# A change to a kernel

A Trainium2 kernel in raw Bass. Each change is traced through the code before it is run; then its result is given, and at the end why.

## The inputs

From the reference program:

~~~python
kernel_name = 'mk_pixart_resid_d1_seqx_r8_bc4d80'
~~~

The reference program's inputs, by name, type and shape:

~~~text
x: float32 [16, 128, 128]
ctx_1024: float32 [16, 128, 128]
cond_1024: float32 [16, 128]
L0_xcond_fusion_W: float32 [128, 256]
L0_xcond_fusion_b: float32 [128]
L0_xcond_ln_gamma: float32 [128]
L0_xcond_ln_beta: float32 [128]
L0_ffn_Wq: float32 [128, 128]
L0_ffn_bq: float32 [128]
L0_ffn_Wk: float32 [128, 128]
L0_ffn_bk: float32 [128]
L0_ffn_Wv: float32 [128, 128]
L0_ffn_bv: float32 [128]
L0_ffn_Wo: float32 [128, 128]
L0_ffn_bo: float32 [128]
L0_ffn_router_w: float32 [128, 1]
L0_ffn_router_b: float32 [1]
L0_ffn_W1: float32 [4, 128, 512]
L0_ffn_b1: float32 [4, 512]
L0_ffn_W2: float32 [4, 512, 128]
L0_ffn_b2: float32 [4, 128]
L0_ffn_ln1_g: float32 [128]
L0_ffn_ln1_b: float32 [128]
L0_ffn_ln2_g: float32 [128]
L0_ffn_ln2_b: float32 [128]
~~~

## The kernel

This version passes the check below. Parts that the changes do not touch are left out, as marked.

~~~python
from contextlib import ExitStack
import concourse.bass as bass
from concourse import mybir
F32 = mybir.dt.float32
BF16 = mybir.dt.bfloat16
F32R = mybir.dt.float32r
I32 = mybir.dt.int32
U32 = mybir.dt.uint32
ALU = mybir.AluOpType
ACT = mybir.ActivationFunctionType
AX = mybir.AxisListType
P = 128
CHUNK = 512
TPC = CHUNK // P
LAYERS = 4
NHEAD = 16
HD = P // NHEAD
NE = 4
DFF = 512
FC = DFF // P
EPS = 1e-5
CLAMP_LO, CLAMP_HI = 1e-8, 1.0 - 1e-8
RSQRT_MAGIC = float(0x5F1FFF77)
RSQRT_STEPS = ((0.7038757896311395, 1.6818510386049268), (0.50000015752812, 1.5000004725843))
VPITCH = 2048 + 128
# ... lines 26 to 32 stand in the diff
    B, S, D = x.shape
    NT = B
    NG = NT // TPC
    assert (S, D) == (P, P) and NT % TPC == 0
    SCALE = float(HD) ** -0.5
    with ExitStack() as stack:
        def sb(name, shape, dt=F32):
            return stack.enter_context(nc.sbuf_tensor(name, shape, dt))
        def sem(name):
            return stack.enter_context(nc.semaphore(name))
        bank = [stack.enter_context(nc.psum_tensor(f"bank{i}", [P, 512], F32)) for i in range(8)]
# ... lines 44 to 48 left out
        quad_mask = sb("quad_mask", [P, 4])
        sel_k = sb("sel_k", [P, 4, 6, 32], F32R)
        sel_q = sb("sel_q", [P, 4, 5, 32], F32R)
        ctx_rows = sb("ctx_rows", [P, LAYERS, P])
        gate_wT = sb("gate_wT", [P, LAYERS, P + 1])
# ... lines 54 to 59 left out
        w1_hi, w1_lo = (sb(n, [P, NE, DFF], F32R) for n in ("w1_hi", "w1_lo"))
        w2_s = sb("w2_s", [P, NE, FC, P])
        rb_bc = sb("rb_bc", [P, 1])
        bv_bc, bo_bc, g2_bc, b2ln_bc = (sb(n, [P, P]) for n in ("bv_bc", "bo_bc", "g2_bc", "b2ln_bc"))
        b2_blk = sb("b2_blk", [TPC * NE, TPC, P])
# ... lines 65 to 68 left out
        with nc.sbuf_tensor("work", [P, NHEAD, CHUNK], F32) as work:
            pass
        q_m = sb("q_m", [P, NHEAD, CHUNK], F32R)
# ... lines 72 to 97 left out
        w1_in = probs[:, 0, :, :].rearrange("p (e a) q -> p e (a q)", e=NE)
# ... lines 99 to 108 left out
        mask = sb("mask", [P, TPC, NE])
        maskT = fw_rows[0:TPC * NE, 0, :]
# ... lines 111 to 116 left out
        w_cur u_ready gated decay s_ready rows_ready coef n_dve n_act cols_ready h_ready dve1
        fus_p fus_s fusT_p x1_r xn_r xnT_p xnT_s q_p q_hi_r q_lo_r k_p k_hi_r k_lo_r v_p v_r
        ks_p ks_act ks_dve qs_p qm_act qm_dve xnb_r
        sc_p mx_r mneg_r diag_r st_p exp_r pv_p sums_r att_r wo_p r1_r xh1_r xh1T_p xaT_s xa_hi_r xa_lo_r key_p mask_r
        maskT_p maskT_s b2_p hid_p relu_r y_p ym_r acc0_r acc_r xh2_r fin_pool o_r dve2""".split()
# ... lines 122 to 127 left out
        def chunk_of(k):
            c = (k % STEPS) // 2
# ... lines 130 to 139 left out
        def wait(eng, name, value):
            if not isinstance(value, int) or value > 0:
                eng.wait_ge(s[name], value)
        def token_stats(dve, ch, src, slot, first=0, between=None):
            for i in range(TPC):
                last = dve.bn_stats(st[:, slot, first + i, :], src(i))
# ... lines 146 to 149 left out
        class Coefficients:
            LINKS = 12
            def __init__(self, dve, ch, slot, n, at=0):
                self.dve, self.ch, self.i = dve, ch, at
# ... lines 154 to 157 left out
            def next(self, links=1):
                for _ in range(links):
                    ins = self.link(self.i)
# ... lines 161 to 167 left out
            def link(self, i):
                dve = self.dve
                even_m, even_v, odd_m, odd_v = self.mean_var
                msum, mdif, m2, v, y, w = self.tmp
                dve.wait_ge(self.ch.sm, self.ch.base + self.before)
                if i == 0:
                    dve.tensor_tensor(msum, even_m, odd_m, ALU.add)
                    dve.tensor_tensor(mdif, even_m, odd_m, ALU.subtract)
                    return dve.scalar_tensor_tensor(out=m2, in0=even_v, scalar=P * EPS, in1=odd_v,
                                                    op0=ALU.add, op1=ALU.add)
                if i == 1:
                    return dve.scalar_tensor_tensor(out=w, in0=mdif, scalar=0.25, in1=mdif,
                                                    op0=ALU.mult, op1=ALU.mult)
                if i == 2:
                    return dve.scalar_tensor_tensor(out=v, in0=m2, scalar=1.0 / P, in1=w,
                                                    op0=ALU.mult, op1=ALU.add)
                if i == 3:
                    return dve.tensor_scalar(w.bitcast(U32), v.bitcast(U32), 1, None, ALU.logical_shift_right)
                if i == 4:
                    return dve.tensor_scalar(y.bitcast(I32), w.bitcast(I32), -1.0, RSQRT_MAGIC,
                                             ALU.mult, ALU.add)
                if i < 11:
                    step, j = divmod(i - 5, 3)
                    half, one_and_half = RSQRT_STEPS[step]
                    if j == 0:
                        return dve.scalar_tensor_tensor(out=w, in0=y, scalar=-half, in1=y,
                                                        op0=ALU.mult, op1=ALU.mult)
                    if j == 1:
                        return dve.tensor_tensor(w, w, v, ALU.mult)
                    return dve.scalar_tensor_tensor(out=self.rstd if step else y, in0=w, scalar=one_and_half,
                                                    in1=y, op0=ALU.add, op1=ALU.mult)
                return dve.scalar_tensor_tensor(out=self.nmr, in0=msum, scalar=-0.5, in1=self.rstd,
                                                op0=ALU.mult, op1=ALU.mult)
        def normalise(dve, dst, src, slot, first=0, between=None):
            for i in range(TPC):
                last = dve.tensor_scalar(dst(i), src(i), co[:, slot, 0, first + i:first + i + 1],
                                         co[:, slot, 1, first + i:first + i + 1], ALU.mult, ALU.add)
# ... lines 205 to 207 left out
        def u_bank(k, layer0):
            return bank[(k // 2) % 2 if layer0 else k % 2]
# ... lines 210 to 215 left out
        def _(sp):
            xr = x.rearrange("b s d -> s b d")
            r = 0
            for v in (cond[0:LAYERS, :], ln_gamma, ln_beta, fusion_b, bq, bk, ln1_g, ln1_b,
                      b1.rearrange("e (c d) -> (e c) d", d=P)):
                v2 = v if len(v.shape) == 2 else v.rearrange("(o d) -> o d", o=1)
                if r == 0:
                    sp.dma_start(x_rows[:, 0:TPC, :], xr[:, 0:TPC, :]).then_inc(x_in[0], 16)
                    sp.dma_start(ctx_rows[:, :, :], ctx_w[0:LAYERS].rearrange("l h i -> h l i")).then_inc(s["ctx_in"], 16)
# ... lines 225 to 235 left out
            for t in range(TPC):
                sp.dma_start(b2_blk[NE * t:NE * t + NE, t, :], b2).then_inc(s["b2_in"], 16)
            sp.dma_start(w1_in, w1.rearrange("e d f -> d e f")).then_inc(s["w1_in"], 16)
            for e in range(NE):
# ... lines 240 to 246 left out
        def _(pool):
# ... lines 248 to 260 left out
            def decay(l, k, dirs=1):
                n, i = l * STEPS + k, k % 4
                wait(pool, "gated", n + dirs)
# ... lines 264 to 270 left out
            for k in range(0, STEPS, 2):
                decay(0, k, dirs=2)
            with pool.Fori(1, LAYERS) as l:
                for k in range(STEPS):
# ... lines 275 to 282 left out
            for e in range(NE):
                pool.tensor_scalar(w1_hi[:, e, :], w1_in[:, e, :], 1.0, 1.0, ALU.mult, ALU.mult).then_inc(s["w1_split"], 1)
            for e in range(NE):
                pool.wait_ge(s["w1_split"], NE + e)
# ... lines 287 to 294 left out
            def add_expert(g, e):
                pool.wait_ge(s["ym_r"], NE * g + e + 1)
                if e == 1:
                    pool.wait_ge(s["acc0_r"], g + 1)
                else:
                    pool.wait_ge(s["acc_r"], (NE - 1) * g + e - 1)
# ... lines 301 to 341 left out
            for e in range(1, NE - 1):
# ... lines 343 to 345 left out
        def _(pe):
            def turn(dst, src, n=P):
                return pe.transpose(dst, src, ident[0:n, 0:n])
            pe.wait_ge(s["ident_done"], 4)
            pe.wait_ge(s["ctx_in"], 16)
            for l in range(LAYERS):
# ... lines 352 to 360 left out
            def gate_in(l, k, layer0=False):
                n = l * STEPS + k
                if layer0:
                    wait(pe, "gated", n - 2)
# ... lines 365 to 370 left out
                wait(pe, "gated", n - 1)
                wait(pe, "h_ready", n - STEPS + 1)
                pe.matmul(u_bank(k, False)[:, :], gate_cur[:, 0:P], h[k % 2][:, chunk_of(k)],
                          start=True, stop=True).then_inc(s["u_ready"], 1)
            def to_rows(l, k):
                n, m = l * STEPS + k, l * (STEPS // 2) + k // 2
                if isinstance(l, int) and l == 0 and k < 4:
                    pe.wait_ge(s["x_cols"], k + 1)
                wait(pe, "s_ready", n + 1)
                wait(pe, "n_dve" if k % 2 == 0 else "n_act", m - 1)
                src = h[k % 2][:, chunk_of(k)]
                for t in range(TPC):
                    dst = rows_bank(k)[:, t * P:(t + 1) * P]
                    pe.matmul(dst, s_buf[:, k % 4, t * P:(t + 1) * P], ident[:, :], is_transpose=True,
                              start=True, stop=False)
                    last = pe.matmul(dst, src[:, t * P:(t + 1) * P], ident[:, :], is_transpose=True,
                                     start=False, stop=True)
                last.then_inc(s["rows_ready"], 1)
            def to_cols(l, k):
                n, m = l * STEPS + k, l * (STEPS // 2) + k // 2
                wait(pe, "n_dve" if k % 2 == 0 else "n_act", m + 1)
                wait(pe, "h_ready", n - 1)
                for t in range(TPC):
                    last = turn(cols_bank(k)[:, t * P:(t + 1) * P], n_buf[:, k % 4, t, :])
                last.then_inc(s["cols_ready"], 1)
# ... lines 396 to 398 left out
            def window(l, j, first=0, last=PAIRS, gates=True, layer0=False):
                if first <= j - 2 < last:
                    to_rows(l, 2 * j - 3)
                if gates:
                    gate_in(l, 2 * j, layer0)
                    if not layer0:
                        gate_in(l, 2 * j + 1)
                if first <= j - 3 < last:
                    to_cols(l, 2 * j - 6)
                    to_cols(l, 2 * j - 5)
                if first <= j - 1 < last:
                    to_rows(l, 2 * j - 2)
            for j in range(PAIRS):
                window(0, j, layer0=True)
# ... lines 413 to 420 left out
            with pe.Fori(1, LAYERS) as l:
                for j in range(PAIRS):
                    window(l, j, first=-PAIRS)
# ... lines 424 to 427 left out
            def turn_fusion(g, dst=bank[7]):
                pe.wait_ge(s["fus_s"], g + 1)
                for t in range(TPC):
                    last = turn(dst[:, t * P:(t + 1) * P], fus[:, t * P:(t + 1) * P])
                last.then_inc(s["fusT_p"], 1)
# ... lines 433 to 442 left out
            def stack_keys(g):
                pe.wait_ge(s["k_lo_r"], g + 1)
                if isinstance(g, int) and g == 0:
                    pe.wait_ge(s["q_lo_r"], 1)
                wait(pe, "mx_r", NHEAD * g)
                wait(pe, "exp_r", NHEAD * g)
                for j in range(4):
                    for at, src in ((2, k_hi), (0, k_lo)):
                        w = sel_k[:, j, at:at + 4, :].rearrange("p b c -> p (b c)")
                        last = pe.matmul(bank[j][:, :], w, src[:, :], start=(at > 0), stop=(at == 0))
                    last.then_inc(s["ks_p"], 1)
            def stack_queries(g):
# ... lines 455 to 464 stand in the diff
                for t in range(TPC):
# ... lines 466 to 475 stand in the diff
                                     k_st[:, j, t * P:(t + 1) * P], start=True, stop=True)
                last.then_inc(s["sc_p"], 1)
            def shifted_scores(g, t):
                for j in range(4):
                    wait(pe, "exp_r", NHEAD * g + 4 * t + j - 1)
                    dst = bank[2 + j % 2]
                    k_t, q_t = k_st[:, j, t * P:(t + 1) * P], q_m[:, 4 * j:4 * j + 4, t * P:(t + 1) * P]
# ... lines 483 to 508 left out
            def back_to_cols(g, moe):
                pe.wait_ge(s["xh1_r"], g + 1)
                if moe:
                    pe.wait_ge(s["relu_r"], NE * FC * g)
# ... lines 513 to 515 left out
            def router(g):
# ... lines 517 to 520 left out
                wait(pe, "ym_r", NE * g)
# ... lines 522 to 525 left out
            def turn_mask(g):
                pe.wait_ge(s["mask_r"], g + 1)
                turn(bank[5][0:TPC * NE, 0:P], mask[:, :, :].rearrange("p t e -> p (t e)")).then_inc(s["maskT_p"], 1)
# ... lines 529 to 532 left out
            def hidden(g, e, behind=(), flip=0, pieces=range(FC)):
                for c in pieces:
                    if c < 2 and behind:
                        name, value = behind[c]
                        pe.wait_ge(s[name], value)
                    wait(pe, "relu_r", NE * FC * g + FC * e + c - 1)
                    at, dst = slice(c * P, (c + 1) * P), bank[6 + (c + flip) % 2]
                    pe.matmul(dst[:, :], w1_hi[:, e, at], xa_hi[:, :], start=True, stop=False)
                    pe.matmul(dst[:, :], w1_lo[:, e, at], xa_hi[:, :], start=False, stop=False)
                    if e == 0 and c == 0:
                        pe.wait_ge(s["xa_lo_r"], g + 1)
                    pe.matmul(dst[:, :], w1_hi[:, e, at], xa_lo[:, :], start=False, stop=True).then_inc(s["hid_p"], 1)
            def expert_out(g, e, t):
                if t == 0:
                    pe.wait_ge(s["relu_r"], NE * FC * g + FC * (e + 1))
                    if e:
                        pe.wait_ge(s["ym_r"], NE * g + e)
                for c in range(FC):
                    last = pe.matmul(bank[5][:, t * P:(t + 1) * P], hid[:, e % 2, c, t * P:(t + 1) * P],
                                     w2_s[:, e, c, :], start=(c == 0), stop=(c == FC - 1))
                if t == TPC - 1:
                    last.then_inc(s["y_p"], 1)
            def expert(g, e):
                for t in range(TPC):
                    expert_out(g, e, t)
            def group(g, moe=True, more=True):
# ... lines 559 to 562 left out
                if moe:
                    hidden(m, 1, (("v_r", g + 1), ("fus_s", g + 2)) if more else (), flip=more)
                shifted_scores(g, 1)
                weighted_values(g, 0, moe)
                if more:
                    if moe:
                        pe.wait_ge(s["relu_r"], NE * FC * m + 2 * FC)
                    turn_fusion(g + 1)
                if moe:
                    expert(m, 1)
# ... lines 573 to 576 left out
                if moe:
                    hidden(m, 2, (("x1_r", g + 2), ("xnT_s", g + 2)) if more else (), flip=more)
                shifted_scores(g, 3)
                if more:
                    if moe:
                        pe.wait_ge(s["relu_r"], NE * FC * m + 3 * FC)
                    queries_keys(g + 1)
                weighted_values(g, 2, moe)
# ... lines 585 to 609 stand in the diff
                       pieces=range(3))
                if more:
                    score_for_max(g + 1, 0, 0)
                turn_mask(g)
                hidden(g, 0, pieces=(3,))
                if more:
                    score_for_max(g + 1, 0, 1)
                routed_bias(g)
                if not more:
                    hidden(g, 1)
                expert_out(g, 0, 0)
                if more:
                    score_for_max(g + 1, 0, 2)
                expert_out(g, 0, 1)
                if more:
# ... lines 625 to 642 stand in the diff
            stack_queries(0)
            for j in range(4):
                score_for_max(0, 0, j)
            pe.wait_ge(s["h_ready"], LAYERS * STEPS)
            values(0)
            for name, v in (("w1_split", 2 * NE), ("w2_in", 64), ("b2_in", 64), ("rw_in", 16), ("pool_init", 5 + 3 * TPC)):
                pe.wait_ge(s[name], v)
# ... lines 650 to 653 left out
            hidden(NG - 1, 2)
            expert(NG - 1, 1)
            hidden(NG - 1, 3)
            expert(NG - 1, 2)
            expert(NG - 1, 3)
        @block.scalar
        def _(act):
# ... lines 661 to 663 left out
            act.activation(gate_wT[:, :, 0:P], tiles(bank[0][:, :]), ACT.Identity).then_inc(s["prep_cols"], 1)
            act.wait_ge(s["prep_T"], 2)
            act.activation(vec[:, :], bank[1][:, 0:NVEC], ACT.Identity)
            act.activation(gate_wT[:, :, P], bank[1][:, R_COND:R_COND + LAYERS], ACT.Identity).then_inc(s["prep_cols"], 1)
            act.wait_ge(s["prep_cols"], 2)
            def x_cols(c):
                act.wait_ge(s["x_rowsT"], c + 1)
                act.activation(xT[:, c * CHUNK:(c + 1) * CHUNK], rows_bank(c)[:, :], ACT.Identity).then_inc(s["x_cols"], 1)
            def gates(l, k, layer0=False):
                n, i = l * STEPS + k, k % 4
                dirs = 2 if layer0 else 1
                wait(act, "u_ready", n + dirs)
                wait(act, "decay", 2 * (n - 2))
                src = u_bank(k, layer0)[:, :]
                bias = gate_wT[:, 0, P:P + 1] if layer0 else gate_cur[:, P:P + 1]
                act.activation(z_buf[:, i, :], src, ACT.Sigmoid, bias=bias)
                act.activation(t_buf[:, i, :], src, ACT.Tanh, bias=bias).then_inc(s["gated"], dirs)
            def norm(l, k):
                n, m = l * STEPS + k, l * (STEPS // 2) + k // 2
                slot = (k // 2) % 2
                wait(act, "coef", m + 1)
                wait(act, "cols_ready", n - 3)
                for t in range(TPC):
                    last = act.activation(n_buf[:, k % 4, t, :], rows_bank(k)[:, t * P:(t + 1) * P], ACT.Identity,
                                          scale=co[:, slot, 0, TPC + t:TPC + t + 1],
                                          bias=co[:, slot, 1, TPC + t:TPC + t + 1])
                last.then_inc(s["n_act"], 1)
            def affine(l, k):
                wait(act, "cols_ready", l * STEPS + k + 1)
                act.activation(h[k % 2][:, chunk_of(k)], cols_bank(k)[:, :], ACT.Identity,
                               scale=col(R_GAMMA), bias=col(R_BETA)).then_inc(s["h_ready"], 1)
            def window(l, j, first=0, last=PAIRS, gated=True, layer0=False):
                if gated:
                    gates(l, 2 * j, layer0)
                if first <= j - 3 < last:
                    norm(l, 2 * j - 5)
                if gated and not layer0:
                    gates(l, 2 * j + 1)
                if first <= j - 3 < last:
                    affine(l, 2 * j - 6)
                    affine(l, 2 * j - 5)
            x_cols(0)
            for j in range(PAIRS):
                window(0, j, layer0=True)
                for c in ((1, 2), (), (3,), ())[j]:
                    x_cols(c)
                if j == 1:
                    act.wait_ge(s["prep_T"], 3)
                    act.activation(fwT[:, :, :], bank[6][:, 0:2 * P].rearrange("p (a h) -> p a h", a=2),
                                   ACT.Identity).then_inc(s["prep_cols"], 1)
            with act.Fori(1, LAYERS) as l:
                act.wait_ge(s["u_ready"], l * STEPS)
                act.wait_ge(s["gated"], l * STEPS)
                act.activation(gate_cur[:, :], gate_wT[:, bass.ds(l, 1), :].rearrange("p o c -> p (o c)"),
                               ACT.Identity).then_inc(s["w_cur"], 1)
                act.wait_ge(s["w_cur"], l)
                for j in range(PAIRS):
                    window(l, j, first=-PAIRS)
            def fusion(g, src=bank[6]):
                act.wait_ge(s["fus_p"], g + 1)
                act.activation(fus[:, :], src[:, :], ACT.Identity, bias=col(R_FB)).then_inc(s["fus_s"], 1)
            def xn_cols(g, src=bank[6]):
                act.wait_ge(s["xnT_p"], g + 1)
                act.activation(xnT[:, :], src[:, :], ACT.Identity).then_inc(s["xnT_s"], 1)
            def queries_keys(g, q_bank=bank[6], k_bank=bank[7]):
                act.wait_ge(s["k_p"], g + 1)
                act.activation(k_hi[:, :], k_bank[:, :], ACT.Identity, bias=col(R_BK)).then_inc(s["k_hi_r"], 1)
                act.wait_ge(s["q_p"], g + 1)
                act.activation(q_hi[:, :], q_bank[:, :], ACT.Identity, bias=col(R_BQ)).then_inc(s["q_hi_r"], 1)
            def key_stacks(g):
                for j in (0, 2):
# ... lines 735 to 744 stand in the diff
                for j in range(4):
                    act.wait_ge(s["st_p"], NHEAD * g + 4 * t + j + 1)
                    act.activation(probs[:, t % 2, 4 * j:4 * j + 4, :], tiles(bank[2 + j % 2][:, :]), ACT.Exp,
                                   scale=SCALE).then_inc(s["exp_r"], 1)
            def prob_sums(g, t):
                act.wait_ge(s["pv_p"], TPC * g + t + 1)
                act.activation(sums[64:128, :], bank[4][64:128, 0:P], ACT.Identity)
                act.activation(sums[0:64, :], bank[4][0:64, P:2 * P], ACT.Identity).then_inc(s["sums_r"], 1)
            def xa_cols(g):
                act.wait_ge(s["xh1T_p"], g + 1)
                for dst, done in ((xaT, "xaT_s"), (xa_hi, "xa_hi_r")):
                    act.activation(dst[:, :], bank[6][:, :], ACT.Identity, scale=col(R_G1),
                                   bias=col(R_B1LN)).then_inc(s[done], 1)
            def relu(g, e, flip=0, pieces=range(FC)):
                for c in pieces:
                    act.wait_ge(s["hid_p"], NE * FC * g + FC * e + c + 1)
                    act.activation(hid[:, e % 2, c, :], bank[6 + (c + flip) % 2][:, :], ACT.Relu,
                                   bias=col(R_B1 + FC * e + c)).then_inc(s["relu_r"], 1)
            def mask_rows(g):
                act.wait_ge(s["maskT_p"], g + 1)
                act.activation(maskT[:, :], bank[5][0:TPC * NE, 0:P], ACT.Identity).then_inc(s["maskT_s"], 1)
            def group(g, moe=True, more=True):
# ... lines 767 to 770 left out
                if moe:
                    relu(m, 1, flip=more)
# ... lines 773 to 777 left out
                    xn_cols(g + 1)
                if moe:
                    relu(m, 2, flip=more)
                exps(g, 3)
                if more:
                    queries_keys(g + 1)
                prob_sums(g, 2)
# ... lines 785 to 817 stand in the diff
            group(NG - 1, more=False)
            for e in range(1, NE):
                relu(NG - 1, e)
# ... lines 821 to 826 stand in the diff
                    token_stats(dve, ch, lambda t: x_rows[:, TPC * c + t, :], 2, TPC * i)
                return Coefficients(dve, ch, 2, TPC * len(chunks))
            def x_norm(chunks, links):
                ch.then(links.finish())
                for i, c in enumerate(chunks):
                    normalise(dve, lambda t: n_buf[:, c, t, :], lambda t: x_rows[:, TPC * c + t, :],
                              2, TPC * i).then_inc(s["x_norm"], 1)
# ... lines 834 to 839 left out
            dve.reduce_sum(quad_mask[:, :], head_mask[:, :].rearrange("p (q i) -> p i q", i=4),
                           AX.X).then_inc(s["mask_done"], 1)
            for blocks, n, value in ((sel_k[:, :, 0:2, :], 2, 0.0), (sel_k[:, :, 4:6, :], 2, 0.0), (sel_k[:, :, 2:4, :], 2, 1.0),
                                     (sel_q[:, :, 0::2, :], 3, 0.0), (sel_q[:, :, 1::2, :], 2, 1.0)):
                eye = ident[:, :].rearrange("p (j c) -> p j c", c=32).unsqueeze(2).to_broadcast([P, 4, n, 32])
                last = dve.tensor_scalar(blocks, eye, value, None, ALU.mult)
            last.then_inc(s["mask_done"], 1)
            dve.wait_ge(s["pool_init"], 5)
            def clip(ch, l, k, layer0=False):
                n, d = l * STEPS + k, k % 2
                a = a_buf[d][:, (k // 2) % 2, :, slice(1, P) if d == 0 else slice(0, P - 1)]
                wait(dve, "decay", 2 * (n + (2 if layer0 and d == 0 else 1)))
                ch.mark(dve.tensor_scalar(a, a, CLAMP_LO, CLAMP_HI, ALU.max, ALU.min))
                return ch.n
            def scan(ch, l, k, clipped, layer0=False):
                n, d, i = l * STEPS + k, k % 2, ((k - k % 2) if layer0 else k) % 4
# ... lines 856 to 862 left out
            def stats(ch, l, k, between):
                wait(dve, "rows_ready", l * STEPS + k + 1)
                token_stats(dve, ch, lambda i: rows_bank(k)[:, i * P:(i + 1) * P], (k // 2) % 2, TPC * (k % 2),
                            between)
            def norm(l, k, between):
                wait(dve, "coef", l * PAIRS + k // 2 + 1)
                if isinstance(l, int) and l == 0:
                    dve.wait_ge(s["x_rowsT"], NG)
                wait(dve, "cols_ready", l * STEPS + k - 3)
# ... lines 872 to 878 stand in the diff
                    old = Coefficients(dve, ch, j % 2, 2 * TPC, at=SPLIT)
                def old_link():
                    if old and old.i < old.LINKS:
                        final = old.next()
                        if final:
                            final.then_inc(s["coef"], 1)
                def new_link():
                    if new and new.i < SPLIT:
                        new.next()
                if first <= j - 1 < last:
                    for k in (2 * j - 2, 2 * j - 1):
                        stats(ch, l, k, between=old_link)
                    new = Coefficients(dve, ch, (j - 1) % 2, 2 * TPC)
                while old and old.i < old.LINKS:
# ... lines 893 to 898 stand in the diff
                    for k in (2 * j, 2 * j + 1):
                        clipped = clip(ch, l, k, layer0)
                        new_link()
                        if side:
                            side.next(2)
                        scan(ch, l, k, clipped, layer0)
                        new_link()
                        if side:
                            side.next(2)
                while new and new.i < SPLIT:
                    new_link()
            for j in range(PAIRS):
                links = x_stats((3,)) if j == 0 else None
                window(ch, 0, j, layer0=True, side=links)
                if j == 0:
                    x_norm((3,), links)
            PER_LAYER = 2 * STEPS + PAIRS * (Coefficients.LINKS - 1)
            before = ch.n
            with dve.Fori(1, LAYERS) as l:
                ch = Chain(dve, s["dve1"], (l - 1) * PER_LAYER + before)
                for j in range(PAIRS):
                    window(ch, l, j, first=-PAIRS)
                assert ch.n == PER_LAYER
            class Norm:
                LINKS = Coefficients.LINKS
                def __init__(self, ch, src):
                    self.src = src
                    token_stats(dve, ch, src, 2)
                    self.co = Coefficients(dve, ch, 2, TPC)
                def link(self, n=1):
                    if self.co.i + n < self.co.LINKS:
                        self.co.next(n)
# ... lines 931 to 938 stand in the diff
                ch.then(dve.tensor_tensor(x1[:, :, :], tiles(fused[:, :]), x_g, ALU.add))
                norm = Norm(ch, lambda i: x1[:, i, :])
                dve.tensor_copy(x_g, x1[:, :, :]).then_inc(s["x1_r"], 1)
                return norm
            def finish_front(ch, g, norm):
                wait(dve, "xnb_r", g)
                norm.finish(ch, lambda i: xn[:, i, :], "xn_r")
# ... lines 946 to 953 stand in the diff
                    dve.wait_ge(s[ready], g + 1)
                    dve.scalar_tensor_tensor(out=lo[:, :], in0=src[:, :], scalar=col(bias), in1=hi[:, :].bitcast(F32),
                                             op0=ALU.add, op1=ALU.subtract).then_inc(s[done], 1)
            def key_stacks(g):
                for j in (1, 3):
# ... lines 959 to 968 stand in the diff
                dve.wait_ge(s["v_p"], g + 1)
                for half, dst in enumerate(v_dims):
                    at = slice(64 * half, 64 * half + 64)
                    src = tiles(src_bank[:, :])[:, :, at].rearrange("p t (h y) -> p t h y", y=HD)
                    bias = bv_bc[:, at].rearrange("p (h y) -> p h y", y=HD).unsqueeze(1).to_broadcast([P, TPC, 8, HD])
                    last = dve.tensor_tensor(dst, src, bias, ALU.add)
                last.then_inc(s["v_r"], 1)
            def maxima(g, t, between=no_link):
                def negate(j):
                    at = slice(4 * j, 4 * j + 4)
                    dve.wait_ge(s["mx_r"], NHEAD * g + 4 * t + j + 1)
                    dve.tensor_scalar(mneg[:, t % 2, at], mx[:, t % 2, at], -1.0, None, ALU.mult).then_inc(s["mneg_r"], 1)
# ... lines 981 to 990 left out
            def attended(ch, g, t, between=no_link):
# ... lines 992 to 997 left out
                at = slice(t * P, (t + 1) * P)
                dve.tensor_tensor(att[0:64, at], bank[4][0:64, 0:P], sums[64:128, :], ALU.mult)
                dve.tensor_tensor(att[64:128, at], bank[4][64:128, P:2 * P], sums[0:64, :],
# ... lines 1001 to 1007 left out
            def floor(ch, dst, src, flag):
                ch.then(dve.tensor_copy(ki[:, :], src))
                ch.then(dve.tensor_copy(dst, ki[:, :]))
                ch.then(dve.tensor_tensor(flag, dst, src, ALU.is_gt))
# ... lines 1012 to 1015 left out
            def route(ch, g):
# ... lines 1017 to 1020 left out
                ch.then(dve.tensor_scalar(quarter, fl, 1.0 / NE, None, ALU.mult))
                floor(ch, fq, quarter, flag)
                ch.then(dve.scalar_tensor_tensor(out=fl, in0=fq, scalar=-float(NE), in1=fl, op0=ALU.mult, op1=ALU.add))
                wait(dve, "maskT_p", g)
                for e in range(NE):
                    last = dve.tensor_scalar(mask[:, :, e], fl, float(e), None, ALU.is_equal)
                last.then_inc(s["mask_r"], 1)
            def masked(g, e):
                dve.wait_ge(s["y_p"], NE * g + e + 1)
                if e == 3:
                    dve.wait_ge(s["acc_r"], 3 * g + 1)
                dve.tensor_tensor(ym[:, e % 2, :, :], tiles(bank[5][:, :]),
                                  mask[:, :, e:e + 1].to_broadcast([P, TPC, P]), ALU.mult).then_inc(s["ym_r"], 1)
            def first_expert(g):
                masked(g, 0)
                dve.wait_ge(s["b2_p"], g + 1)
                dve.wait_ge(s["ym_r"], NE * g + 1)
# ... lines 1038 to 1041 left out
            def finish_second(ch, g, norm):
                wait(dve, "o_r", g)
                dve.wait_ge(s["xh1T_p"], min(g + 2, NG) if isinstance(g, int) else g + 2)
                norm.finish(ch, lambda i: xh2[:, i, :], "xh2_r")
            def group(ch, g, moe=True, more=True):
# ... lines 1047 to 1051 left out
                norm = front_rows(ch, g + 1) if more else None
                link = norm.link if more else no_link
                attended(ch, g, 0, between=link)
                link()
                if moe:
                    masked(m, 1)
                    link()
                maxima(g, 3, between=link)
                if more:
                    finish_front(ch, g + 1, norm)
                attended(ch, g, 1)
                if more:
                    low_parts(g + 1)
                attended(ch, g, 2)
                if more:
                    key_stacks(g + 1)
                attended(ch, g, 3)
# ... lines 1069 to 1077 stand in the diff
                if moe:
                    masked(m, 3)
                xa_low(g)
                route(ch, g)
                norm = second_norm(ch, m) if moe else None
                if more:
                    maxima(g + 1, 0, between=norm.link if moe else no_link)
                if moe:
                    finish_second(ch, m, norm)
            ch = Chain(dve, s["dve2"])
            low_parts(0, bank[0], bank[1])
            key_stacks(0)
            dve.wait_ge(s["s_ready"], LAYERS * STEPS)
            dve.wait_ge(s["cols_ready"], LAYERS * STEPS)
            query_heads(0)
            maxima(0, 0)
            dve.wait_ge(s["pool_init"], 5 + 3 * TPC)
            dve.wait_ge(s["bc_in"], 16 * 5)
            value_rows(0)
            group(ch, 0, moe=False)
            before, PER_GROUP = ch.n, 3 * (Norm.LINKS + 1) + 1 + TPC + 11
            with dve.Fori(1, NG - 1) as g:
                ch = Chain(dve, s["dve2"], (g - 1) * PER_GROUP + before)
                group(ch, g)
                assert ch.n == PER_GROUP, ch.n
            ch = Chain(dve, s["dve2"], before + (NG - 2) * PER_GROUP)
            group(ch, NG - 1, more=False)
            first_expert(NG - 1)
            for e in range(1, NE):
                masked(NG - 1, e)
            dve.wait_ge(s["ym_r"], NE * NG)
            dve.wait_ge(s["acc_r"], 3 * NG - 1)
            dve.tensor_tensor(acc[:, :, :], acc[:, :, :], ym[:, (NE - 1) % 2, :, :], ALU.add).then_inc(s["acc_r"], 1)
# ... lines 1111 to 1138 left out
~~~

## The check

Each version is built for the chip and then run in the instruction-level simulator with its race detector on. The run must end, and the outputs must be finite and agree with the reference within bounds. A version can fail by a data race, a semaphore race, a deadlock, NaN or inf, wrong values, a read of memory that it has not written, or a refusal by the build. The simulator fills memory that was never written with NaN and refuses most reads of bytes that still belong to an earlier tile.

## Change 1, to the kernel above

~~~diff
--- before.py
+++ after.py
@@ -26,7 +26,7 @@
 R_COND, R_GAMMA, R_BETA, R_FB, R_BQ, R_BK, R_G1, R_B1LN, R_B1 = 0, 4, 5, 6, 7, 8, 9, 10, 11
 NVEC = R_B1 + NE * FC
 STEPS = 8
-QUADS_ACT, QUADS_DVE = ((0, 2), (2, 0), (3, 1)), ((1, 3),)
+QUADS_ACT, QUADS_DVE = ((0, 2), (0, 2, 3)), ((1, 3), (1,))
 PAIRS = STEPS // 2
 def build(nc, x, ctx_w, cond, fusion_w, fusion_b, ln_gamma, ln_beta, wq, bq, wk, bk, wv, bv, wo, bo,
           router_w, router_b, w1, b1, w2, b2, ln1_g, ln1_b, ln2_g, ln2_b, out):
@@ -455,10 +455,10 @@
                 pe.wait_ge(s["q_lo_r"], g + 1)
                 pe.wait_ge(s["ks_act"], 2 * g + 2)
                 pe.wait_ge(s["ks_dve"], 2 * g + 2)
-                for j, b in enumerate((2, 3, 0, 1)):
+                for j in range(4):
                     for at, src in ((1, q_hi), (0, q_lo)):
                         w = sel_q[:, j, at:at + 4, :].rearrange("p b c -> p (b c)")
-                        last = pe.matmul(bank[b][:, :], w, src[:, :], start=(at > 0), stop=(at == 0))
+                        last = pe.matmul(bank[j][:, :], w, src[:, :], start=(at > 0), stop=(at == 0))
                     last.then_inc(s["qs_p"], 1)
             def values(g, dst=bank[7]):
                 pe.wait_ge(s["k_lo_r"], g + 1)
@@ -466,10 +466,14 @@
                     last = pe.matmul(dst[:, t * P:(t + 1) * P], xnT[:, t * P:(t + 1) * P], wv_s[:, :],
                                      start=True, stop=True)
                 last.then_inc(s["v_p"], 1)
+            def quad_ready(g, j):
+                if isinstance(g, int) and g == 0:
+                    return ("qm_act", "qm_dve")[j % 2], 1 + j // 2
+                return (("qm_act", 3 * g), ("qm_dve", g + 2), ("qm_act", 3 * g + 1), ("qm_act", 3 * g + 2))[j]
             def score_for_max(g, t, j):
-                if t == 0 and j == 0:
-                    pe.wait_ge(s["qm_act"], len(QUADS_ACT) * (g + 1))
-                    pe.wait_ge(s["qm_dve"], len(QUADS_DVE) * (g + 1))
+                if t == 0:
+                    name, value = quad_ready(g, j)
+                    pe.wait_ge(s[name], value)
                 wait(pe, "mx_r", NHEAD * g + 4 * t + j - 1)
                 for i in range(4):
                     last = pe.matmul(bank[j % 2][:, i * P:(i + 1) * P], q_m[:, 4 * j + i, t * P:(t + 1) * P],
@@ -585,25 +589,29 @@
                 if more:
                     stack_keys(g + 1)
                 else:
-                    hidden(m, 3, pieces=range(2))
+                    hidden(m, 3)
                 weighted_values(g, 3, moe)
                 if more:
                     stack_queries(g + 1)
                 if more and moe:
                     hidden(m, 3, (("q_lo_r", g + 2), ("k_lo_r", g + 2)), pieces=range(2))
                 if not more:
-                    hidden(m, 3, pieces=range(2, FC))
+                    expert_out(m, 2, 0)
+                    expert_out(m, 2, 1)
                 project(g)
                 if more and moe:
                     hidden(m, 3, pieces=range(2, FC))
-                if moe:
+                if not more:
+                    expert_out(m, 2, 2)
+                    expert_out(m, 2, 3)
+                    expert(m, 3)
+                elif moe:
                     expert(m, 2)
-                if more:
-                    if moe:
-                        pe.wait_ge(s["relu_r"], NE * FC * g)
+                    pe.wait_ge(s["relu_r"], NE * FC * g)
+                if more:
                     values(g + 1)
                 back_to_cols(g, moe)
-                if moe:
+                if moe and more:
                     expert(m, 3)
                 router(g)
                 hidden(g, 0, (("xa_hi_r", g + 1), ("v_r", g + 2)) if more else (("xa_hi_r", g + 1), ("xa_hi_r", g + 1)),
@@ -625,18 +633,21 @@
                     score_for_max(g + 1, 0, 3)
                 expert_out(g, 0, 2)
                 expert_out(g, 0, 3)
-            window(LAYERS - 1, PAIRS, gates=False)
-            to_rows(LAYERS - 1, STEPS - 1)
+            to_rows(LAYERS - 1, STEPS - 3)
             pe.wait_ge(s["h_ready"], (LAYERS - 1) * STEPS + 2)
             pe.wait_ge(s["gated"], LAYERS * STEPS)
             fusion(0, bank[0])
+            to_cols(LAYERS - 1, STEPS - 6)
+            to_cols(LAYERS - 1, STEPS - 5)
+            to_rows(LAYERS - 1, STEPS - 2)
+            turn_fusion(0, bank[1])
+            to_rows(LAYERS - 1, STEPS - 1)
             to_cols(LAYERS - 1, STEPS - 4)
-            turn_fusion(0, bank[1])
             to_cols(LAYERS - 1, STEPS - 3)
-            window(LAYERS - 1, PAIRS + 2, gates=False)
             turn_xn(0, bank[0])
             pe.wait_ge(s["attw_in"], 64)
             queries_keys(0, bank[0], bank[1])
+            window(LAYERS - 1, PAIRS + 2, gates=False)
             pe.wait_ge(s["ones_done"], 1)
             pe.wait_ge(s["mask_done"], 3)
             stack_keys(0)
@@ -735,10 +746,10 @@
                     act.wait_ge(s["ks_p"], 4 * g + j + 1)
                     act.activation(k_st[:, j, :], bank[j][:, :], ACT.Identity).then_inc(s["ks_act"], 1)
             def query_heads(g, n):
-                j, b = QUADS_ACT[n]
+                j = QUADS_ACT[not isinstance(g, int) or g > 0][n]
                 act.wait_ge(s["qs_p"], 4 * g + j + 1)
                 for i in range(4):
-                    last = act.activation(q_m[:, 4 * j + i, :], bank[b][:, :], ACT.Identity, scale=quad_mask[:, i:i + 1])
+                    last = act.activation(q_m[:, 4 * j + i, :], bank[j][:, :], ACT.Identity, scale=quad_mask[:, i:i + 1])
                 last.then_inc(s["qm_act"], 1)
             def exps(g, t):
                 wait(act, "pv_p", TPC * g + t - 1)
@@ -785,33 +796,36 @@
                 if more:
                     key_stacks(g + 1)
                 else:
-                    relu(m, 3, pieces=range(2))
+                    relu(m, 3)
                 prob_sums(g, 3)
                 if more:
                     query_heads(g + 1, 0)
                     if moe:
                         relu(m, 3, pieces=range(2))
                     query_heads(g + 1, 1)
-                if moe:
-                    relu(m, 3, pieces=range(2, FC))
-                if more:
+                    if moe:
+                        relu(m, 3, pieces=range(2, FC))
                     query_heads(g + 1, 2)
                 xa_cols(g)
                 relu(g, 0, pieces=range(3))
                 mask_rows(g)
                 relu(g, 0, pieces=(3,))
-            window(LAYERS - 1, PAIRS, gated=False)
+            norm(LAYERS - 1, STEPS - 5)
             fusion(0, bank[0])
+            affine(LAYERS - 1, STEPS - 6)
+            affine(LAYERS - 1, STEPS - 5)
             window(LAYERS - 1, PAIRS + 1, gated=False)
-            window(LAYERS - 1, PAIRS + 2, gated=False)
+            norm(LAYERS - 1, STEPS - 1)
             xn_cols(0, bank[0])
             queries_keys(0, bank[0], bank[1])
+            affine(LAYERS - 1, STEPS - 2)
+            affine(LAYERS - 1, STEPS - 1)
             key_stacks(0)
             act.wait_ge(s["mask_done"], 3)
             act.wait_ge(s["s_ready"], LAYERS * STEPS)
             act.wait_ge(s["cols_ready"], LAYERS * STEPS)
-            for n in range(3):
-                query_heads(0, n)
+            query_heads(0, 0)
+            query_heads(0, 1)
             group(0, moe=False)
             with act.Fori(1, NG - 1) as g:
                 group(g)
@@ -821,6 +835,8 @@
         @block.vector
         def _(dve):
             ch = Chain(dve, s["dve1"])
+            def no_link():
+                pass
             def x_stats(chunks):
                 for i, c in enumerate(chunks):
                     dve.wait_ge(x_in[c], 16)
@@ -872,7 +888,8 @@
                 normalise(dve, lambda i: n_buf[:, k % 4, i, :], lambda i: rows_bank(k)[:, i * P:(i + 1) * P],
                           (k // 2) % 2, between=between).then_inc(s["n_dve"], 1)
             SPLIT = 7
-            def window(ch, l, j, first=0, last=PAIRS, scans=True, layer0=False, side=None):
+            def window(ch, l, j, first=0, last=PAIRS, scans=True, layer0=False, side=None,
+                       before_norm=no_link):
                 old = new = None
                 if first <= j - 2 < last:
                     wait(dve, "n_act", l * PAIRS + j - 3)
@@ -893,6 +910,7 @@
                     old_link()
                     if side:
                         side.link()
+                before_norm()
                 if old:
                     norm(l, 2 * j - 4, between=new_link)
                 if scans:
@@ -931,8 +949,6 @@
                 def finish(self, ch, dst, name):
                     ch.then(self.co.finish())
                     normalise(dve, dst, self.src, 2).then_inc(s[name], 1)
-            def no_link():
-                pass
             def front_rows(ch, g, fused=bank[7]):
                 dve.wait_ge(s["fusT_p"], g + 1)
                 x_g = x_rows[:, bass.ds(g * TPC, TPC), :]
@@ -946,8 +962,7 @@
             ch = Chain(dve, s["dve1"], before + (LAYERS - 1) * PER_LAYER)
             window(ch, LAYERS - 1, PAIRS, scans=False)
             front = front_rows(ch, 0, fused=bank[1])
-            window(ch, LAYERS - 1, PAIRS + 1, scans=False, side=front)
-            finish_front(ch, 0, front)
+            window(ch, LAYERS - 1, PAIRS + 1, scans=False, side=front, before_norm=lambda: finish_front(ch, 0, front))
             def low_parts(g, q_bank=bank[6], k_bank=bank[7]):
                 for lo, hi, src, bias, ready, done in ((k_lo, k_hi, k_bank, R_BK, "k_hi_r", "k_lo_r"),
                                                        (q_lo, q_hi, q_bank, R_BQ, "q_hi_r", "q_lo_r")):
@@ -959,10 +974,10 @@
                     dve.wait_ge(s["ks_p"], 4 * g + j + 1)
                     dve.tensor_copy(k_st[:, j, :], bank[j][:, :]).then_inc(s["ks_dve"], 1)
             def query_heads(g):
-                for j, b in QUADS_DVE:
+                for j in QUADS_DVE[not isinstance(g, int) or g > 0]:
                     dve.wait_ge(s["qs_p"], 4 * g + j + 1)
                     for i in range(4):
-                        last = dve.tensor_scalar(q_m[:, 4 * j + i, :], bank[b][:, :], quad_mask[:, i:i + 1], None,
+                        last = dve.tensor_scalar(q_m[:, 4 * j + i, :], bank[j][:, :], quad_mask[:, i:i + 1], None,
                                                  ALU.mult)
                     last.then_inc(s["qm_dve"], 1)
             def value_rows(g, src_bank=bank[7]):
@@ -1069,9 +1084,12 @@
                 if more:
                     query_heads(g + 1)
                 norm = first_norm(ch, g)
+                if not more:
+                    norm.link(1)
+                    masked(m, 2)
                 wait(dve, "xh1T_p", g)
                 norm.finish(ch, lambda i: xh[:, i, :], "xh1_r")
-                if moe:
+                if moe and more:
                     masked(m, 2)
                 if more:
                     value_rows(g + 1)
~~~

### Trace

**1. Hunks in order.**
- QUADS tables: ACT takes quads (0,2) for group 0 and (0,2,3) later. DVE takes (1,3), then (1,).
- stack_queries: quad j goes to bank j, not to (2,3,0,1).
- score_for_max: one wait per quad, through `quad_ready`, on qm_act/qm_dve.
- PE group: the last group runs hidden(m,3) whole, splits expert 2 around project, and puts expert(m,3) before back_to_cols. The relu_r wait moves under `elif moe`.
- PE tail: new order of to_rows/to_cols, fusion(0), turn_fusion and turn_xn.
- ACT: query_heads bank, the last group's relu, tail order, two query_heads for group 0.
- DVE: `no_link` moves up, `before_norm` hook, query_heads, masked(m,2) earlier in the last group.

**2. Counts of qm_act and qm_dve.** ACT increments twice for group 0 and three times per later group, so group g starts from 2+3(g-1) = 3g-1.
- Group 1: quads 0, 2, 3 end at 3, 4, 5. `quad_ready(1, j)` asks 3, 4, 5 for j = 0, 2, 3.
- - Group 3: start 8, quads at 9, 10, 11; asked 9, 10, 11.
- DVE: 2 after group 0, then 2+g. Asked g+2 for j=1.
- Group 0: ("qm_act",1), ("qm_dve",1), ("qm_act",2), ("qm_dve",2), matching (0,2) and (1,3).

group(0) passes the int 1, so `g > 0` is true, and loop values are not int, so producer and consumer pick the same branch. Each semaphore has one in-order incrementer. No counting fault.

**3. Does a score matmul overwrite a stacked query not yet read?** score_for_max writes `bank[j % 2]`. j=0 writes bank 0, whose stack is quad 0, and its wait is for quad 0. j=1 writes bank 1 and waits for quad 1. j=2 and j=3 reuse banks 0 and 1 behind mx_r. Quads 2 and 3 sit in banks 2 and 3, which shifted_scores(g,0) writes; PE has by then waited for both in the j=2 and j=3 scores. Under the old bank order this per-quad wait would have been too weak; `bank[j]` on both sides makes it exact.

**4. Does stack_queries find its banks free?** It waits ks_act and ks_dve at 2g+2, which is both evacuations by each engine for groups 0..g. Banks 0..3 have been copied to k_st. The q_m bytes of the previous group were last read by PE matmuls issued before; matmuls complete in program order per the Trainium skill's TensorE page, so qs_p implies those reads ended.

**5. Tail, which steps remain.** The last loop window (l=3, j=3) on PE does to_rows 3 and 4 and to_cols 0 and 1. Remaining are to_rows 5,6,7 and to_cols 2..7. New list: rows 5, fusion, cols 2, cols 3, rows 6, turn_fusion, rows 7, cols 4, cols 5, turn_xn, queries_keys, window(6) = cols 6,7. Complete, each once. ACT remaining: norm 3,5,7 and affine 2..7. New: norm 3, fusion, affine 2,3, window(5) = norm 5, affine 4,5, norm 7, xn_cols, queries_keys, affine 6,7. Complete.

**6. Can the tail deadlock?** Values with l=3, n=24+k:
- PE rows 5: s_ready 30, n_act 13 (norm 1), done in the loop. h_ready 26 and gated 32 come from the loop.
- cols 2: n_dve 14, h_ready 25. cols 3: n_act 14 from norm(3), whose coef 14 is from the loop; h_ready 26.
- rows 6: n_dve 14. turn_fusion: fus_s from ACT fusion, which follows norm 3. rows 7: n_act 14.
- DVE window(4): stats 6 and 7 need rows_ready 31, 32, now available. It then raises coef 15; norm 4 needs cols_ready 25.
- front_rows needs fusT_p. window(5) waits n_act 14, raises coef 16, then finish_front gives xn_r, then norm 6 needs cols_ready 27.
- PE cols 4: n_dve 15, h_ready 27 (affine 2). cols 5: n_act 15 (norm 5, coef 15), h_ready 28. turn_xn follows xn_r.
- ACT norm 7: coef 16, cols_ready 28. xn_cols and queries_keys follow PE. Affine 6 needs cols_ready 31: PE cols 6 wants n_dve 16 and h_ready 29 (affine 4). cols 7 wants n_act 16, h_ready 30.

Every edge points backward; no cycle.

**7. Tail PSUM.** Bank 0 and 1 (u banks) are free after gated 32. Turn_fusion into bank 1 leaves bank 0 alone. Queries_keys reuses bank 1 after xn_r, which follows DVE's read of bank 1 in front_rows. Stack_keys(0) waits k_lo_r and q_lo_r, and comes after cols 4..7, whose n_dve/n_act waits show the rows banks were read. rows_bank and cols_bank are defined in left-out lines; the n-4 and n-2 reuse waits fit four and two banks apart from 0 and 1. values(0) into bank 7 waits h_ready 32.

**8. Does finishing the front norm inside window(5) disturb the chain?** By then `old` is exhausted and the hook runs before `norm`. front uses slot 2, old slot 1. Norm 6 still waits coef 16. The number of marks is unchanged, and the next Chain is on dve2. `no_link` is defined before `window` takes it as default. xnb_r with value 0 is skipped, as before.

**9. Moved writes in SBUF.** ACT writes fus while scans 6 and 7 may still run, and writes xnT, k_hi and q_hi while PE may still read n_buf slots 2 and 3. If any of these lay in the region "work" shared with q_m, this would race. The declarations are in left-out lines. Visible evidence is that query_heads waits s_ready and cols_ready at 32 before writing q_m, and that q_m replaces `work`; fus is written with `sb`-like plain slicing and no such wait. Left open, modest risk. Within h, fusion(0) reads the chunk of steps 0,1 (h_ready 26) and affine 2 writes the next chunk.

**10. Last group, PE and ACT.** hidden(m,3) c=0 waits relu_r 16m+11, which frees bank 6; c=2 waits 16m+13. ACT relu(m,3) runs all four with flip 0, before prob_sums(g,3), without needing later PE work. expert_out(m,2,0) waits relu_r 16m+12 and ym_r 4m+2, so bank 5 was read by masked(m,1). Does project land in bank 5 between halves? Its lines are left out. In the ordinary path hidden pieces 0,1 may be unread in 6/7, queries occupy 0..3, and expert(m,2) follows project with only relu_r and ym_r waits; only bank 4 fits.

**11. Last group, DVE.** first_norm needs wo_p (project, behind attended 3). Then masked(m,2) needs y_p 4m+3, from expert_out t=3 right after project. It raises ym_r 4m+3, which PE expert(m,3) waits for; relu_r 16m+16 holds. Then DVE finish gives xh1_r for back_to_cols, which waits relu_r 16g. masked(m,3) waits y_p 4m+4, already issued, and acc_r 3m+1 from the pool's expert 1. If masked(m,2) had stayed after finish no cycle would arise either. ym[0] was consumed by DVE for expert 0. mask is rewritten only later in route. `norm.link(1)` advances one link and finish does the rest.

**12. Ordinary groups.** The relu_r wait at 16g is still executed whenever more and moe. For g=0 neither form waits. ACT order of query_heads and relu pieces is unchanged; the quads 0, 2, 3 come in qs_p order.

**13. Weighing.** No printed line gives a fault. The riskiest access is score_for_max writing bank 0 or 1 after a single-quad wait, closed by `bank[j]` in stack_queries together with the counts 3g and g+2. The remaining doubt is unseen aliasing of fus, xnT, k_hi with the recurrence buffers. The forecast is a pass, with a data race as the next candidate.

Verdict before the run: it passes the check (chance of passing: 84 in 100).

### Result

The version passed the check.

## Why change 1 passed

A near version failed with a data race:

~~~text
PsumBankConflict: PSUM bank conflict (core 0): PE WRITE(bank0) and the earlier Activation READ(bank0) both use PSUM bank 0, partitions 0-31, and nothing orders them: the earlier instruction is Activation instruction #178 and engine PE is only synchronized with Activation instructions through #174.
Prior Instruction I-2529 : ACT Activation out=[dt.float32r@q_m_set+5632:[[8192, 128], [1, 512]]] in=[dt.float32@bank0_set:[[512, 128], [1, 512]], 0, dt.float32@quad_mask_set+3:[[4, 128], [1, 1]], 0] func=ActivationFunctionType.Identity  update:S[qm_act]++1
[cut]
~~~

From that version to this one (the hunks that bear on the fault; 4 others are left out):

~~~diff
--- before.py
+++ after.py
@@ -27,5 +27,5 @@
 NVEC = R_B1 + NE * FC
 STEPS = 8
-QUADS_ACT, QUADS_DVE = ((0, 2), (2, 0), (3, 1)), ((1, 3), (3, 1))
+QUADS_ACT, QUADS_DVE = ((0, 2), (0, 2, 3)), ((1, 3), (1,))
 PAIRS = STEPS // 2
 def build(nc, x, ctx_w, cond, fusion_w, fusion_b, ln_gamma, ln_beta, wq, bq, wk, bk, wv, bv, wo, bo,
@@ -456,8 +456,8 @@
                 pe.wait_ge(s["ks_act"], 2 * g + 2)
                 pe.wait_ge(s["ks_dve"], 2 * g + 2)
-                for j, b in enumerate((2, 3, 0, 1)):
+                for j in range(4):
                     for at, src in ((1, q_hi), (0, q_lo)):
                         w = sel_q[:, j, at:at + 4, :].rearrange("p b c -> p (b c)")
-                        last = pe.matmul(bank[b][:, :], w, src[:, :], start=(at > 0), stop=(at == 0))
+                        last = pe.matmul(bank[j][:, :], w, src[:, :], start=(at > 0), stop=(at == 0))
                     last.then_inc(s["qs_p"], 1)
             def values(g, dst=bank[7]):
@@ -744,8 +747,8 @@
                     act.activation(k_st[:, j, :], bank[j][:, :], ACT.Identity).then_inc(s["ks_act"], 1)
             def query_heads(g, n):
-                j, b = QUADS_ACT[n]
+                j = QUADS_ACT[not isinstance(g, int) or g > 0][n]
                 act.wait_ge(s["qs_p"], 4 * g + j + 1)
                 for i in range(4):
-                    last = act.activation(q_m[:, 4 * j + i, :], bank[b][:, :], ACT.Identity, scale=quad_mask[:, i:i + 1])
+                    last = act.activation(q_m[:, 4 * j + i, :], bank[j][:, :], ACT.Identity, scale=quad_mask[:, i:i + 1])
                 last.then_inc(s["qm_act"], 1)
             def exps(g, t):
@@ -969,9 +974,9 @@
                     dve.wait_ge(s["ks_p"], 4 * g + j + 1)
                     dve.tensor_copy(k_st[:, j, :], bank[j][:, :]).then_inc(s["ks_dve"], 1)
-            def query_heads(g, quads=QUADS_DVE[:1]):
-                for j, b in quads:
+            def query_heads(g):
+                for j in QUADS_DVE[not isinstance(g, int) or g > 0]:
                     dve.wait_ge(s["qs_p"], 4 * g + j + 1)
                     for i in range(4):
-                        last = dve.tensor_scalar(q_m[:, 4 * j + i, :], bank[b][:, :], quad_mask[:, i:i + 1], None,
+                        last = dve.tensor_scalar(q_m[:, 4 * j + i, :], bank[j][:, :], quad_mask[:, i:i + 1], None,
                                                  ALU.mult)
                     last.then_inc(s["qm_dve"], 1)
~~~

`score_for_max` for t = 0 now waits for one quad at a time, yet it writes `bank[j % 2]`. Its j = 0 matmuls write bank 0, so the quad waited for must be the one stacked there. `bank[j]` in `stack_queries` and in both `query_heads` makes it so: quad 0 lies in bank 0 and quad 1 in bank 1. The counts agree: ACT raises `qm_act` to 2 in group 0 and by 3 later, so quads 0, 2, 3 of group 1 end at 3, 4, 5, as `quad_ready` asks.

The near version had `enumerate((2, 3, 0, 1))`, with quad 2 in bank 0. Its waits in `score_for_max` are not printed; no printed hunk touches them, and the message fits a wait per quad. Its message names an ACT read of bank 0 into `q_m_set+5632`. 5632 / 512 = 11 = 4·2 + 3, the last head of quad 2. PE was synchronized through #174, four instructions before #178; a quad takes four activations, so #174 is likely the end of quad 0. The PE write is likely `score_for_max(0, 0, 0)`; its instruction is cut off.

The deciding rule is the PSUM page's: two engines may not access one bank × quadrant at once, and the message applies it. The kernel before the change kept the old bank order safe by waiting for all of `len(QUADS_ACT) * (g + 1)` and `len(QUADS_DVE) * (g + 1)` first.

On a chip. No chip run of this version is shown, and a pass in the simulator leaves that open.

The trace in hindsight. The forecast was right. Step 3 decided it, with step 2's counts: it said that under the old bank order "this per-quad wait would have been too weak", which the near version's message bears out. Steps 7 (rows and columns banks), 9 (aliasing of `fus`, `xnT`, `k_hi`; which chunk is read), 10 ("only bank 4 fits") and 11 (who consumes ym[0]) rested on left-out lines or a guess. The pass settles these for the checker: no conflict or wrong value came of them. It does not show which banks or bytes they use.

To carry over. When one wait for all readers is split into a wait per piece, check for each write that the waits passed by then cover the readers of the piece held in the bank being overwritten, not just the piece the matmul needs as input.
